# A change to a kernel

A Trainium2 kernel in raw Bass. Each change is traced through the code before it is run; then its result is given, and at the end why.

## The inputs

From the reference program:

~~~python
kernel_name = 'mk_vit_tower_postln_d2_tok_img1024_r4_d6d796'
~~~

The reference program's inputs, by name, type and shape:

~~~text
x: float32 [16, 96, 96, 3]
L0_tok_W_proj: float32 [256, 768]
L0_tok_b_proj: float32 [256]
L0_tok_pos_emb: float32 [36, 256]
L0_attn_Wq: float32 [256, 256]
L0_attn_Wk: float32 [64, 256]
L0_attn_Wv: float32 [64, 256]
L0_attn_W1: float32 [1024, 256]
L0_attn_W2: float32 [256, 1024]
L0_ffn_fast_b: float32 [16, 16]
L0_ffn_w_fc: float32 [1024, 256]
L0_ffn_w_proj: float32 [256, 1024]
L0_ffn_u: float32 [1024, 16]
L0_ffn_v: float32 [16, 256]
L0_ffn_gate: float32 []
L1_attn_Wqkv: float32 [256, 768]
L1_attn_Wout: float32 [256, 256]
L1_ffn_ln_w: float32 [256]
L1_ffn_ln_b: float32 [256]
L1_ffn_router_w: float32 [256, 8]
L1_ffn_gate_w: float32 [8, 256, 512]
L1_ffn_up_w: float32 [8, 256, 512]
L1_ffn_down_w: float32 [8, 512, 256]
L1_ffn_sh_gate: float32 [256, 512]
L1_ffn_sh_up: float32 [256, 512]
L1_ffn_sh_down: float32 [512, 256]
~~~

## The kernel

This version passes the check below. Parts that the changes do not touch are left out, as marked.

~~~python
from contextlib import ExitStack
import numpy as np
import concourse.bass as bass
from concourse import mybir
ALU = mybir.AluOpType
ACT = mybir.ActivationFunctionType
F32 = mybir.dt.float32
F32R = mybir.dt.float32r
BF16 = mybir.dt.bfloat16
I32 = mybir.dt.int32
AX = mybir.AxisListType
P = 128
IMAGES = 16
SEQ = 36
# ... lines 15 to 17 left out
D = 256
# ... lines 19 to 22 left out
HC = HID // P
# ... lines 24 to 30 left out
INNER = 512
IC = INNER // P
EW = 2 * DC * INNER + IC * D
# ... lines 34 to 38 left out
SETS = 4
# ... lines 40 to 46 left out
for _name, _n in (("ident", P), ("cos", SEQ), ("sin", SEQ), ("odd", 2), ("causal", SEQ), ("iota", EXPERTS),
# ... lines 48 to 51 left out
def program(nc, patches, w_patch, patch_bias, pos, qkv0, w1, w2, w_fc, w_proj, u, v, fast_b, gate, qkv1, w_out,
            ln_w, ln_b, ln_w_row, ln_b_row, router, experts, shared, consts, out):
    ctx = ExitStack()
    with ctx:
        def sb(name, shape, dt=F32):
            return ctx.enter_context(nc.sbuf_tensor(name, shape, dt))
        def sem(name):
            return ctx.enter_context(nc.semaphore(name))
# ... lines 60 to 77 left out
        fc_nat = sh[:, 0:HC * D].rearrange("p (a b) -> p a b", a=HC)
# ... lines 79 to 104 left out
        soft = sb("soft", [P, 2, 32, 64])
# ... lines 106 to 129 left out
        def const(name):
            a, n = CONST[name]
            return cst[:, a:a + n]
        ident, ones = const("ident"), const("ones")
        fc_scale, proj_scale = sm(HC), sm(DC)
        fc_half, fc_nhalf, proj_half, proj_nhalf = sm(HC), sm(HC), sm(DC), sm(DC)
        fc_rs = sm(HC)
        smax, srec = sm(32), sm(32)
# ... lines 138 to 148 left out
        sflat = soft[:, :, :, :].rearrange("p a b c -> p (a b c)")
        slot_x = sflat[:, 0:SLOTS * ROW].rearrange("p (a b) -> p a b", a=SLOTS)
        xsT = sflat[:, SLOTS * ROW:SLOTS * ROW + 2 * DC * SLOT].rearrange("p (n c t) -> p n c t", n=2, c=DC)
        shmid = big[:, 0:IC * TOK].rearrange("p (a b) -> p a b", a=IC)
        _b = IC * TOK
        mids = big[:, _b:_b + 2 * INNER].rearrange("p (n a) -> p n a", n=2)
        hmT = oT[:, :, :].rearrange("p a b -> p (a b)")[:, 0:2 * INNER].rearrange("p (n c t) -> p n c t", n=2, c=IC)
# ... lines 156 to 168 left out
        ps = ctx.enter_context(nc.psum_tensor("ps", [P, 8, 512], F32))
        def bank(i):
            return ps[:, i, :]
        L = {n: sem("in_" + n) for n in (
            "patches0", "patches1", "patches2", "patches3", "patches4", "patches5", "wp0", "wp1", "wp2",
            "wp3", "wp4", "wp5", "bias", "small", "consts", "qkv0",
            "w1", "w2", "fc", "proj", "qkv1", "wo", "shared")}
        in_ex = [sem(f"in_ex{e}") for e in range(EXPERTS)]
        dve_step = sem("dve_step")
        embedded = sem("embedded")
        h_ready = sem("h_ready")
        pads_zero = sem("pads_zero")
        qk_done = sem("qk_done")
        w_grouped = sem("w_grouped")
        raw_out = sem("raw_out")
        swapped = sem("swapped")
        cos_done = sem("cos_done")
        sin_done = sem("sin_done")
        roped = sem("roped")
        v_again = sem("v_again")
        k_roped = sem("k_roped")
        k_ready = sem("k_ready")
        k_ready2 = sem("k_ready2")
# ... lines 192 to 197 stand in the diff
        o_norm = sem("o_norm")
        o_half = sem("o_half")
        up_done = sem("up_done")
        up_act = sem("up_act")
        relu_ready = sem("relu_ready")
        hi_ready = sem("hi_ready")
        sq_ready = sem("sq_ready")
        x_hi_ready = sem("x_hi_ready")
        x_lo_ready = sem("x_lo_ready")
        t_hi_ready = sem("t_hi_ready")
        t_lo_ready = sem("t_lo_ready")
        u_zero = sem("u_zero")
        fb_ready = sem("fb_ready")
        fb_zero = sem("fb_zero")
        mid_ready = sem("mid_ready")
        down_done = sem("down_done")
        x_ready = sem("x_ready")
        tm_done = sem("tm_done")
# ... lines 216 to 252 left out
        base_ld = [sem(f"base_ld{s}") for s in range(SLOTS)]
        half_set = sem("half_set")
        q4_ready = sem("q4_ready")
        ratio_ready = sem("ratio_ready")
        max_ready = sem("max_ready")
        ohot_ready = sem("ohot_ready")
        score_ready = sem("score_ready")
        xe_times, xe_plus = sem("xe_times"), sem("xe_plus")
        in_rows = sem("in_rows")
        ids_set = sem("ids_set")
        yidx_ready = sem("yidx_ready")
        shdown_done, base_ready = sem("shdown_done"), sem("base_ready")
        def model(n, H):
            return 4 + 2 * H if n < 2 else 6 * H
        def normed(n, H):
            return 4 + 2 * H if n < 2 else 2 + 2 * H
        def shared_bank(t):
            return (2, 4, 6, 3, 5, 7)[t]
        def up_bank(i, g):
# ... lines 272 to 277 stand in the diff
            return 0 if part else 5
        def cols(H):
            return slice(H * HALF, (H + 1) * HALF)
        def chunks_of(n):
            return 3 if n < 2 else 4
        def raw_at(n):
            return 3 * n if n < 2 else 6 + 4 * (n - 2)
        def raw_bank(n, i):
            return (5 + i) if n == 1 else i
        block = ctx.enter_context(nc.Block())
        def keys(layer, H):
            c = DC if layer else 1
            return raws[H][:, 2 * HALF:(2 + c) * HALF].rearrange("p (c t) -> p c t", c=c)
        ring = {}
        for _layer in range(2):
            _steps = [("v", _layer, _s) for _s in range(SETS if _layer else 1)]
            for _s in range(SETS):
                _n = SETS * _layer + _s
                _steps += [("p", _n, r) for r in range(4)]
                _steps += [("v", 0, 1)] if _n == 1 else []
                _steps += [("o", _n - 1)] if _s else []
            _steps.append(("o", SETS * _layer + SETS - 1))
            for _step in _steps:
                ring[_step] = len(ring)
        def ring_bank(*step):
            return 4 + ring[step] % 2
        def values_at(n):
            return ring[("v", n // SETS, n % SETS if n >= SETS else n // 2)] + 1
# ... lines 306 to 308 left out
        def _(sp):
# ... lines 310 to 323 left out
            sp.dma_start(fc_nat, w_fc).then_inc(L["fc"], 16)
            sp.dma_start(w1_sb[:], w1).then_inc(L["w1"], 16)
            sp.wait_ge(o_done, SETS)
# ... lines 327 to 330 left out
            for e in (0, 1, None, 2, 6, 7, 3, 4, 5):
                if e is None:
                    sp.wait_ge(tern_done, 4)
                    sp.dma_start(sh[:], shared).then_inc(L["shared"], 16)
                    continue
# ... lines 336 to 339 left out
                if e == 3:
                    sp.wait_ge(o_done, 2 * SETS)
# ... lines 342 to 355 left out
        def _(pool):
# ... lines 357 to 359 left out
            nc.gpsimd.memset(soft[:, :, :, SEQ:64].rearrange("p n h j -> p (n h) j"), 0.0).then_inc(vb_zero, 1)
# ... lines 361 to 371 left out
            nc.gpsimd.tensor_copy(mask_bf[:, P:P + SEQ], const("causal")).then_inc(mask_ready, 1)
# ... lines 373 to 378 left out
            pool.wait_ge(o_done, SETS)
# ... lines 380 to 382 left out
            nc.gpsimd.tensor_copy(fb4[:, :, 0:RANK],
                                  fb_sb[:, :].unsqueeze(1).to_broadcast([RANK, 4, RANK])).then_inc(fb_ready, 1)
# ... lines 385 to 417 left out
            pool.wait_ge(o_done, 2 * SETS)
# ... lines 419 to 421 left out
            pool.wait_ge(ring_full, ring[("o", 2 * SETS - 1)] + 1)
# ... lines 423 to 428 left out
            for t in range(NT):
# ... lines 430 to 433 left out
                nc.gpsimd.tensor_tensor(xe[0:TILE, t, 0:D], xe[0:TILE, t, 0:D], rows_wb[0:TILE, D:2 * D],
                                        ALU.add).then_inc(xe_plus, 1)
# ... lines 436 to 459 left out
        def _(act):
# ... lines 461 to 466 left out
            def v_in_grouped(H):
                if H == 0:
                    act.wait_ge(v_ones, 2)
                act.wait_ge(ring_full, ring[("v", 0, H)] + 1)
                for q in range(2):
                    for hh in range(2):
# ... lines 473 to 475 left out
                        last = nc.scalar.activation(dst[:, :, :, hh, :],
                                                    src.unsqueeze(2).to_broadcast([SEQ, 16, 2, HD]), ACT.Copy)
                last.then_inc(ring_free, 1)
            def v_in(s):
                if s == 0:
                    act.wait_ge(v_ones, 4)
                act.wait_ge(ring_full, ring[("v", 1, s)] + 1)
# ... lines 483 to 489 left out
            def softmax_exp(n):
                for h in range(2):
                    act.wait_ge(s_sub, 2 * n + h + 1)
                    x = soft[:, n % 2, 16 * h:16 * h + 16, 0:SEQ]
                    nc.scalar.activation(x, x, ACT.Exp).then_inc(s_exp, 1)
            def weights_in(n):
                for r in range(4):
                    act.wait_ge(ring_full, ring[("p", n, r)] + 1)
# ... lines 498 to 501 left out
            def heads_out(n):
                s = n % SETS
                act.wait_ge(ring_full, ring[("o", n)] + 1)
# ... lines 505 to 507 left out
            def keys_in(layer, H):
                act.wait_ge(k_roped, 2 * layer + H + 1)
                c = DC if layer else 1
                nc.scalar.activation(k2[:, 0:c, 1, cols(H)], keys(layer, H), ACT.Copy,
                                     scale=const("odd")[:, 1:2]).then_inc(k_ready2, 1)
# ... lines 513 to 516 left out
            def attention(layer):
                n0 = SETS * layer
                rope_in(layer, 0)
                if layer == 0:
# ... lines 521 to 523 left out
                    softmax_exp(n0)
                else:
# ... lines 526 to 530 left out
                    softmax_exp(n0)
                    v_in(3)
                weights_in(n0)
                softmax_exp(n0 + 1)
                if layer:
                    keys_in(1, 1)
                weights_in(n0 + 1)
# ... lines 538 to 540 left out
                heads_out(n0)
                softmax_exp(n0 + 2)
                weights_in(n0 + 2)
                heads_out(n0 + 1)
                softmax_exp(n0 + 3)
# ... lines 546 to 548 left out
                weights_in(n0 + 3)
                heads_out(n0 + 2)
# ... lines 551 to 561 left out
            heads_out(SETS - 1)
# ... lines 563 to 593 left out
            for i in range(2 * HC):
# ... lines 595 to 597 left out
                nc.scalar.activation(relus[:, i % 4, :], ps[:, i % 4, 0:HALF], ACT.Relu,
                                     scale=fc_scale[:, i % HC:i % HC + 1]).then_inc(relu_ready, 1)
# ... lines 600 to 607 left out
            heads_out(2 * SETS - 1)
            def shared_tanh(i):
                act.wait_ge(up_done, 4 * HC + 2 * i + 1)
                nc.scalar.activation(shmid[:, i % IC, cols(i // IC)], ps[:, up_bank(i, 0), 0:HALF], ACT.Tanh,
# ... lines 612 to 620 left out
            nc.scalar.activation(score[0:TILE, :], lmax[0:TILE, :], ACT.Tanh, scale=0.5).then_inc(score_t, 1)
            act.wait_ge(score_ready, 1)
            shared_tanh(2)
            experts_rows(0)
            shared_tanh(3)
            experts_rows(1)
            shared_tanh(4)
            experts_rows(2)
            for i in range(5, 2 * IC):
                shared_tanh(i)
            def tokens_out(s):
                act.wait_ge(xs_done, s + 1)
                if s >= 2:
                    act.wait_ge(gu_done, s - 1)
                nc.scalar.activation(xsT[:, s % 2, :, :], bank(0)[:, 0:2 * SLOT].rearrange("p (c t) -> p c t", c=DC),
                                     ACT.Copy).then_inc(xs_out, 1)
            def gate_tanh(s):
                act.wait_ge(gu_done, s + 1)
                if s >= 2:
# ... lines 640 to 647 stand in the diff
                n = IC // halves(s)
                for part in range(halves(s)):
                    act.wait_ge(hmT_done, s + part + 1)
                    nc.scalar.activation(hmT[:, s % 2, part * n:(part + 1) * n, :],
                                         bank(middle_bank(part))[:, 0:n * P].rearrange("p (c t) -> p c t", c=n),
                                         ACT.Copy).then_inc(hmT_out, 1)
                if s + 1 < SLOTS:
                    gate_tanh(s + 1)
                if s + 2 < SLOTS:
                    tokens_out(s + 2)
        @block.vector
        def _(dve):
            chain = [0]
            def link(ins):
                chain[0] += 1
                ins.then_inc(dve_step, 1)
                dve.wait_ge(dve_step, chain[0])
            V = nc.vector
            def embedding(H, m):
                dve.wait_ge(embedded, 2 * H + m + 1)
                V.scalar_tensor_tensor(
                    hT[:, m, cols(H)].rearrange("p (b t) -> p b t", t=SEQ),
                    ps[:, 4 + 2 * H + m, 0:HALF].rearrange("p (b t) -> p b t", t=SEQ), pbias[:, m:m + 1],
                    pos_sb[:, m, :].unsqueeze(1).to_broadcast([P, 8, SEQ]), ALU.add, ALU.add).then_inc(h_ready, 1)
# ... lines 672 to 675 left out
            def ternary_scale(nat, half, nhalf, scale, name):
                dve.wait_ge(L[name], 16)
                link(V.tensor_reduce(scale, nat, AX.X, ALU.add, apply_absolute_value=True))
                link(V.tensor_scalar(scale, scale, 1.0 / nat.shape[2], 1e-5, ALU.mult, ALU.max))
                V.tensor_scalar(half, scale, 0.5, None, ALU.mult)
                link(V.tensor_scalar(nhalf, scale, -0.5, None, ALU.mult))
            def ternary(nat, half, nhalf, b, scratch_read):
# ... lines 683 to 689 left out
                V.scalar_tensor_tensor(nat[:, b, :], nat[:, b, :], half[:, b:b + 1], scratch,
                                       ALU.is_gt, ALU.subtract).then_inc(tern_ready, 1)
# ... lines 692 to 699 left out
            def rope_sin(n):
# ... lines 701 to 704 left out
                V.tensor_tensor(s4, s4, const("sin").unsqueeze(1).to_broadcast([P, a, SEQ]),
                                ALU.mult).then_inc(sin_done, 1)
            def rope_cos(n):
                a = chunks_of(n) * 8
                r4 = raws[n % 2][:, 0:a * SEQ].rearrange("p (a t) -> p a t", t=SEQ)
                V.tensor_tensor(r4, r4, const("cos").unsqueeze(1).to_broadcast([P, a, SEQ]),
                                ALU.mult).then_inc(cos_done, 1)
            def rope_add(n):
                raw = raws[n % 2]
                dve.wait_ge(sin_done, n + 1)
                dve.wait_ge(cos_done, n + 1)
                w = chunks_of(n) * HALF
                k = raw[:, 2 * HALF:w]
                V.tensor_tensor(k, k, swp[:, 2 * HALF:w], ALU.add).then_inc(k_roped, 1)
                if n == 2:
                    dve.wait_ge(down_done, 8)
                V.tensor_tensor(qT[:, :, cols(n % 2)], raw[:, 0:2 * HALF].rearrange("p (a t) -> p a t", a=2),
                                swp[:, 0:2 * HALF].rearrange("p (a t) -> p a t", a=2), ALU.add).then_inc(roped, 1)
                dve.wait_ge(k_roped, n + 1)
            def rope_k(layer, H):
                c = DC if layer else 1
                V.tensor_scalar(k2[:, 0:c, 0, cols(H)], keys(layer, H), const("odd")[:, 0:1], None,
# ... lines 727 to 732 stand in the diff
                    dve.wait_ge(ring_full, ring[("p", n - 2, 3)] + 1)
                if n == 0:
                    dve.wait_ge(vb_zero, 2)
                for h in range(2):
                    part = slice(16 * h, 16 * h + 16)
                    V.tensor_tensor(soft[:, n % 2, part, 0:SEQ].rearrange("p (g h) j -> p g h j", g=2),
                                    ps[:, 2 * h:2 * h + 2, 0:8 * SEQ].rearrange("p g (h j) -> p g h j", j=SEQ),
                                    smax[:, part].rearrange("p (g h) -> p g h", g=2).unsqueeze(3).to_broadcast(
                                        [P, 2, 8, SEQ]), ALU.subtract).then_inc(s_sub, 1)
            def scores_norm(n):
                o17 = ps[:, 6:8, 0:16 * (HD + 1)].rearrange("p r (h d) -> p r h d", d=HD + 1)
                dve.wait_ge(o_done, n + 1)
                link(V.reciprocal(srec.rearrange("p (r h) -> p r h", r=2).unsqueeze(3), o17[:, :, :, HD:HD + 1]))
                if n >= 2:
                    dve.wait_ge(ring_full, ring[("o", n - 2)] + 1)
                whole = srec.rearrange("p (r h) -> p r h", r=2).unsqueeze(3).to_broadcast([P, 2, 16, HD])
                into = osb[:, n % 2, :, :].rearrange("p r (h d) -> p r h d", d=HD)
                if n == 2 * SETS - 1:
# ... lines 751 to 754 left out
            def attention(layer):
                n, n0 = 2 * layer, SETS * layer
                rope_swap(n)
                rope_sin(n)
                if layer == 0:
                    embedding(1, 0)
                rope_cos(n)
                rope_add(n)
                rope_k(layer, 0)
                if layer == 0:
                    embedding(1, 1)
                    scores_max(n0)
                    rope_swap(n + 1)
                else:
                    rope_swap(n + 1)
                    scores_max(n0)
                rope_sin(n + 1)
                scores_max(n0 + 1)
                rope_cos(n + 1)
                rope_add(n + 1)
                rope_k(layer, 1)
# ... lines 776 to 786 stand in the diff
                    first_gate(1)
                    fc_block(3)
                    first_gate(2)
                    first_gate(3)
                    fc_block(4)
                else:
                    residual(2, 0)
                    moments_twice(0)
                scores_norm(n0 + 3)
            def fc_block(b):
                ternary(fc_nat, fc_half, fc_nhalf, b, b - 1)
            def first_gate(i):
                dve.wait_ge(up_act, i + 1)
                m = mid[:, i % HC, cols(i // HC)]
                V.scalar_tensor_tensor(m, m, 1.0, ps[:, i % 4, 0:HALF], ALU.add, ALU.mult).then_inc(mid_ready, 1)
            def residual(n, H, scale=None):
                for m in range(2):
                    dve.wait_ge(down_done, 4 * n + 2 * H + m + 1)
                    s = 1.0 if scale is None else scale(m)
                    V.scalar_tensor_tensor(xT[:, m, cols(H)], ps[:, model(n, H) + m, 0:HALF], s, hT[:, m, cols(H)],
                                           ALU.mult, ALU.add).then_inc(x_ready, 1)
            def moments(src, n, twice=False):
# ... lines 809 to 814 left out
                if twice:
                    link(V.tensor_scalar(veps2[0:TILE, :], mv[0:TILE, 1:2 * TH:2], 1.0 + EPS, EPS * EPS, ALU.mult,
                                         ALU.add))
                V.tensor_scalar(veps[0:TILE, :], mv[0:TILE, 1:2 * TH:2], EPS, None, ALU.add).then_inc(var_ready, 1)
            def normalize(dst, src, t):
                return V.tensor_scalar(dst, src, mv[0:TILE, 2 * t:2 * t + 1], rstd[0:TILE, t:t + 1],
                                       ALU.subtract, ALU.mult)
# ... lines 822 to 847 left out
            def norm_twice(H):
                dve.wait_ge(o_done, 2 * SETS)
                dve.wait_ge(rstd2_ready, H + 1)
                for t in range(TH):
                    last = V.tensor_scalar(xn[0:TILE, TH * H + t, :], rows_of(2, H, t), mv[0:TILE, 2 * t:2 * t + 1],
                                           rstd2[0:TILE, t:t + 1], ALU.subtract, ALU.mult)
# ... lines 854 to 858 left out
            def x_low(H):
                for m in range(2):
                    dve.wait_ge(x_hi_ready, 2 * H + m + 1)
                    V.tensor_tensor(x_lo[:, m, cols(H)], ps[:, 4 + 2 * H + m, 0:HALF],
                                    x_hi[:, m, cols(H)].bitcast(F32), ALU.subtract).then_inc(x_lo_ready, 1)
            def t_low(H):
                dve.wait_ge(t_hi_ready, H + 1)
                for g in (1, 3):
                    rows = slice(32 * g, 32 * g + 32)
                    V.tensor_tensor(t4[rows, cols(H)], ps[rows, 5 + 2 * H, 0:HALF], t4[rows, cols(H)].bitcast(F32),
                                    ALU.subtract).then_inc(t_lo_ready, 1)
            def square_low(i):
                dve.wait_ge(hi_ready, i + 1)
                dve.wait_ge(sq_ready, i + 1)
                r = (slice(None), i % HC, cols(i // HC))
                V.tensor_tensor(r_lo[r], squares[:, i % 4, :], r_hi[r].bitcast(F32),
                                ALU.subtract).then_inc(mid_ready, 1)
# ... lines 876 to 881 left out
            ternary_scale(proj_nat, proj_half, proj_nhalf, proj_scale, "proj")
            for b in range(DC):
                ternary(proj_nat, proj_half, proj_nhalf, b, HC + b)
            link(V.reciprocal(fc_rs, fc_scale))
            link(V.tensor_scalar(fc_rs, fc_rs, gate_sb[:, 0:1], None, ALU.mult))
            link(V.tensor_tensor(u_sb[:], u_sb[:], fc_rs.unsqueeze(2).to_broadcast([P, HC, RANK]), ALU.mult))
            dve.wait_ge(u_zero, 1)
            B4 = [P, HC, 2, RANK]
            whole = u_sb[:, :, :].unsqueeze(2).to_broadcast(B4)
            u_hi, u_lo = u4[:, :, 0:2, 0:RANK].bitcast(F32R), u4[:, :, 2:4, 0:RANK].bitcast(F32R)
            link(V.tensor_copy(u_hi, whole))
            V.tensor_tensor(u_lo, whole, u4[:, :, 0:2, 0:RANK], ALU.subtract).then_inc(u_ready, 1)
# ... lines 894 to 916 left out
            def shared_gate(i):
                dve.wait_ge(sh_act, i + 1)
                m = shmid[:, i % IC, cols(i // IC)]
                link(V.scalar_tensor_tensor(m, m, 1.0, ps[:, up_bank(i, 0), 0:HALF], ALU.add, ALU.mult))
                dve.wait_ge(up_done, 4 * HC + 2 * i + 2)
                V.scalar_tensor_tensor(m, m, 0.5, ps[:, up_bank(i, 1), 0:HALF], ALU.mult,
                                       ALU.mult).then_inc(mid_ready, 1)
            def experts_input(H):
                for m in range(2):
                    dve.wait_ge(fm_done, 8 + 2 * H + m + 1)
                    V.tensor_scalar(hT[:, m, cols(H)], ps[:, third(H, m), 0:HALF], lnw[:, m:m + 1],
                                    lnb[:, m:m + 1], ALU.mult, ALU.add).then_inc(h_ready, 1)
# ... lines 929 to 932 left out
            norm_twice(1)
            shared_gate(0)
            experts_input(1)
            shared_gate(1)
            T8 = [TILE, NT, EXPERTS]
            def t8(a):
                return a[0:TILE, :].rearrange("p (t e) -> p t e", e=EXPERTS)
            iota = const("iota")[0:TILE, :].unsqueeze(1).to_broadcast(T8)
            logits = ps[0:TILE, 3, 0:NT * EXPERTS].rearrange("p (t e) -> p t e", e=EXPERTS)
            dve.wait_ge(route_done, 2)
            V.tensor_reduce(lmax[0:TILE, :], logits, AX.X, ALU.max).then_inc(max_ready, 1)
            dve.wait_ge(max_ready, 1)
            link(V.tensor_tensor(t8(gt8), logits, lmax[0:TILE, :].unsqueeze(2).to_broadcast(T8), ALU.is_lt))
            link(V.scalar_tensor_tensor(t8(gt8), t8(gt8), float(EXPERTS), iota, ALU.mult, ALU.add))
            link(V.tensor_reduce(eidx[0:TILE, :], t8(gt8), AX.X, ALU.min))
            V.tensor_tensor(t8(ohot), iota, eidx[0:TILE, :].unsqueeze(2).to_broadcast(T8),
                            ALU.is_equal).then_inc(ohot_ready, 1)
            V.tensor_scalar(here1[0:TILE, :], eidx[0:TILE, :], float(SLOT), float(PART), ALU.mult, ALU.add)
            V.tensor_scalar(here2[0:TILE, :], eidx[0:TILE, :], float(SLOT), float(PART + SLOT), ALU.mult, ALU.add)
# ... lines 952 to 957 stand in the diff
            cnt = ps[:, 5, NT * EXPERTS:(NT + 1) * EXPERTS]
            w8 = wk[:, 0:EXPERTS * STEPS].rearrange("p (e k) -> p e k", k=STEPS)
            link(V.tensor_tensor(w8, cnt.unsqueeze(2).to_broadcast([P, EXPERTS, STEPS]),
                                 const("steps").unsqueeze(1).to_broadcast([P, EXPERTS, STEPS]), ALU.is_gt))
            link(V.tensor_reduce(nslot, w8, AX.X, ALU.add))
            w8 = wk[:, 0:EXPERTS * EXPERTS].rearrange("p (e k) -> p e k", k=EXPERTS)
            link(V.tensor_tensor(w8, nslot.unsqueeze(1).to_broadcast([P, EXPERTS, EXPERTS]),
                                 const("before").rearrange("p (e k) -> p e k", k=EXPERTS), ALU.mult))
            V.tensor_tensor(tmp8[0:TILE, :], ps[0:TILE, 5, 0:NT * EXPERTS], ohot[0:TILE, :], ALU.mult)
            link(V.tensor_reduce(sstart, w8, AX.X, ALU.add))
            V.tensor_tensor(t8(lg), ohot8, sstart[0:TILE, :].unsqueeze(1).to_broadcast(T8), ALU.mult)
            link(V.tensor_reduce(rank[0:TILE, :], t8(tmp8), AX.X, ALU.add))
            V.tensor_reduce(first[0:TILE, :], t8(lg), AX.X, ALU.add)
            w6 = wk[0:TILE, 0:NT * STEPS].rearrange("p (t k) -> p t k", k=STEPS)
            link(V.tensor_tensor(w6, rank[0:TILE, :].unsqueeze(2).to_broadcast([TILE, NT, STEPS]),
                                 const("steps")[0:TILE, :].unsqueeze(1).to_broadcast([TILE, NT, STEPS]), ALU.is_ge))
            V.tensor_tensor(here1[0:TILE, :], here1[0:TILE, :], rank[0:TILE, :], ALU.add)
            link(V.tensor_reduce(npart[0:TILE, :], w6, AX.X, ALU.add))
            V.scalar_tensor_tensor(first[0:TILE, :], first[0:TILE, :], float(SLOT), here2[0:TILE, :], ALU.mult,
                                   ALU.subtract)
            link(V.scalar_tensor_tensor(posf[0:TILE, :], npart[0:TILE, :], float(PART), here1[0:TILE, :], ALU.mult,
# ... lines 979 to 991 stand in the diff
                V.scalar_tensor_tensor(tm[0:TILE, t, :], xn[0:TILE, t, :], ratio[0:TILE, t:t + 1],
                                       ps[0:TILE, shared_bank(t), 0:D], ALU.mult, ALU.add).then_inc(base_ready, 1)
            dve.wait_ge(ratio_ready, 2)
            for t in range(NT):
                base(t)
            def slot_rows():
                for s in range(SLOTS):
                    dve.wait_ge(slot_ld[s], 16)
                back = slot_x[:, :, D:ROW].rearrange("p s o -> p (s o)")
                link(V.scalar_tensor_tensor(ids8, back, float(TOK), const("slot"), ALU.is_ge, ALU.mult))
                V.tensor_scalar(bidx[:, :], back, float(TOK - 1), None, ALU.min)
                V.scalar_tensor_tensor(yidx[:, :], ids8, float(SLOT), back, ALU.mult,
                                       ALU.add).then_inc(yidx_ready, 1)
            def slot_norm(s):
                y = yrow[:, s, :]
                dve.wait_ge(base_ld[s], 16)
                dve.wait_ge(y_done, s + 1)
                V.tensor_tensor(y, bank(6)[:, 0:D], y, ALU.add).then_inc(y_sum, 1)
# ... lines 1010 to 1013 left out
                V.tensor_scalar(var, var, EPS, None, ALU.add).then_inc(y_var, 1)
                dve.wait_ge(y_rstd, s + 1)
                V.tensor_scalar(y, y, ymv[:, 2 * s:2 * s + 1], yrstd[:, s:s + 1], ALU.subtract,
                                ALU.mult).then_inc(y_fin, 1)
            slot_rows()
            for s in range(SLOTS):
                dve.wait_ge(th_done, s + 1)
                h = mids[:, s % 2, :]
                for part in range(halves(s)):
                    at = slice(part * INNER // halves(s), (part + 1) * INNER // halves(s))
                    V.scalar_tensor_tensor(h[:, at], h[:, at], 1.0, bank(1 + 2 * (s % 2))[:, at], ALU.add,
                                           ALU.mult).then_inc(gated, 1)
                    dve.wait_ge(gated, s + part + 1)
                    V.scalar_tensor_tensor(h[:, at], h[:, at], 0.5, bank(2 + 2 * (s % 2))[:, at], ALU.mult,
                                           ALU.mult).then_inc(mids_ready, 1)
                if s:
                    slot_norm(s - 1)
            slot_norm(SLOTS - 1)
        @block.tensor
        def _(pe):
            mm, tr = nc.tensor.matmul, nc.tensor.transpose
            def embed(H, m, k):
                pe.wait_ge(L[f"wp{k}"], 16)
                pe.wait_ge(L[f"patches{3 * H + k // 2}"], 16)
                last = mm(ps[:, 4 + 2 * H + m, 0:HALF], wp_sb[:, k, m * P:(m + 1) * P], pat_sb[:, k, cols(H)],
                          start=(k == 0), stop=(k == PC - 1))
                if k == PC - 1:
                    last.then_inc(embedded, 1)
            def keep_warm(n, into):
# ... lines 1043 to 1049 stand in the diff
            for k in range(2):
                embed(1, 0, k)
            def second_half():
                for k in range(2, PC):
                    embed(1, 0, k)
                for k in range(PC):
                    embed(1, 1, k)
            def projections(layer, H, w, stage):
                n = 2 * layer + H
                if n == 0:
                    pe.wait_ge(w_grouped, 3)
                pe.wait_ge(h_ready, h_at(stage, H))
                if layer and H:
                    pe.wait_ge(raw_out, raw_at(3))
                for i in range(chunks_of(n)):
                    for k in range(DC):
                        last = mm(ps[:, raw_bank(n, i), 0:HALF], w[:, k, i * P:(i + 1) * P], hT[:, k, cols(H)],
                                  start=(k == 0), stop=(k == DC - 1))
                    last.then_inc(qk_done, 1)
            def grouped_values(w, H):
# ... lines 1070 to 1073 left out
                        last = mm(ps[64 * (b % 2):64 * (b % 2) + SEQ, into, at:at + KVW],
                                  hT[:, k, SEQ * b:SEQ * b + SEQ], w[:, k, 2 * D:2 * D + KVW],
                                  start=(k == 0), stop=(k == DC - 1))
                last.then_inc(ring_full, 1)
            def ring_place(*step):
                if ring[step] >= 2:
                    pe.wait_ge(ring_free, ring[step] - 1)
                return ring_bank(*step)
            def set_values(s):
                into = ring_place("v", 1, s)
                for r in range(2):
                    for q in range(2):
                        b = 4 * s + 2 * r + q
                        for k in range(DC):
                            last = mm(ps[64 * q:64 * q + SEQ, into, r * D:(r + 1) * D],
                                      hT[:, k, SEQ * b:SEQ * b + SEQ], qkv1_sb[:, k, 2 * D:3 * D],
                                      start=(k == 0), stop=(k == DC - 1))
                last.then_inc(ring_full, 1)
            def scores(n):
# ... lines 1093 to 1099 stand in the diff
                    for c in range(DC):
                        for q in range(2):
                            b = 4 * s + 2 * r + q
                            at = (2 * r + c) * 2 * SEQ
                            for g in range(4):
                                rows = slice(32 * g, 32 * g + 32)
# ... lines 1106 to 1112 stand in the diff
                    into = bank(ring_place("p", n, r))
                    pe.wait_ge(s_exp, 2 * n + 1 + r // 2)
                    for j in range(4):
                        t = 4 * r + j
                        last = tr(into[:, j * P:(j + 1) * P],
                                  soft[:, n % 2, 2 * t:2 * t + 2, :].rearrange("p a b -> p (a b)"), ident)
                    last.then_inc(ring_full, 1)
            def values(n):
                s = n % SETS
                pe.wait_ge(p_pad, 1)
                if n:
                    pe.wait_ge(o_norm, n)
                pe.wait_ge(ring_free, max(ring[("p", n, 0)] + 1, values_at(n)))
                for g in range(4):
                    for r in range(2):
                        for c in range(DC):
                            if r and c and g < 3:
                                pe.wait_ge(ring_free, ring[("p", n, g + 1)] + 1)
                            t = 4 * g + 2 * r + c
                            h = 8 * c + 2 * g if n >= SETS else 4 * g + 2 * c
# ... lines 1133 to 1138 left out
            def heads(n):
                into = bank(ring_place("o", n))
                for r in range(2):
                    if n == 2 * SETS - 1 and r == 0:
                        pe.wait_ge(o_half, 1)
                    else:
                        pe.wait_ge(o_norm, n + 1)
                    for c in range(DC):
                        at = c * 2 * P + r * P
                        last = tr(into[:, at:at + P], osb[:, n % 2, r, c * P:(c + 1) * P], ident)
                last.then_inc(ring_full, 1)
            def attention(layer, w, stage, between, before_last, in_last=None):
                n0 = SETS * layer
# ... lines 1152 to 1166 left out
                scores(n0)
                if layer:
                    set_values(3)
                else:
                    projections(0, 1, w, stage)
                scores(n0 + 1)
                if layer == 0:
                    pe.wait_ge(raw_out, raw_at(2))
                weights(n0)
                values(n0)
                weights(n0 + 1)
                if layer == 0:
                    grouped_values(qkv0_sb, 1)
                pe.wait_ge(roped, 2 * layer + 2)
                pe.wait_ge(k_ready, 2 * layer + 2)
                pe.wait_ge(k_ready2, 2 * layer + 2)
                scores(n0 + 2)
                heads(n0)
                values(n0 + 1)
                scores(n0 + 3)
                weights(n0 + 2)
                heads(n0 + 1)
# ... lines 1189 to 1198 stand in the diff
                        if m == 0:
                            wait(k)
                        last = mm(ps[:, model(n, H) + m, 0:HALF], w[:, k, m * P:(m + 1) * P], src[:, k, cols(H)],
                                  start=(k == 0), stop=(k == depth - 1))
                    last.then_inc(down_done, 1)
            def token_major(n, H):
                pe.wait_ge(x_ready, 4 * n + 2 * H + 2)
                for t in range(TH):
                    for m in range(2):
                        at = (t % 2) * D + m * P
                        last = tr(ps[0:TILE, model(n, H) + t // 2, at:at + P],
                                  xT[:, m, H * HALF + t * TILE:H * HALF + (t + 1) * TILE], ident)
                last.then_inc(tm_done, 1)
            def back(n, H, src):
                for m in range(2):
                    for t in range(TH):
                        last = tr(ps[:, third(H, m) if n == 2 else normed(n, H) + m, t * TILE:(t + 1) * TILE],
                                  src[0:TILE, TH * H + t, m * P:(m + 1) * P], ident[0:TILE, 0:TILE])
                    last.then_inc(fm_done, 1)
# ... lines 1218 to 1226 left out
            def first_chunks():
                pe.wait_ge(L["w1"], 16)
                pe.wait_ge(ring_free, ring[("o", 1)] + 1)
                pe.wait_ge(s_sub, 2 * SETS)
# ... lines 1231 to 1235 left out
            heads(SETS - 1)
            pe.wait_ge(mid_ready, HC - 2)
            for s in range(2, SETS):
                pe.wait_ge(ring_free, ring[("o", s)] + 1)
                for m in range(2):
# ... lines 1241 to 1243 left out
                    if s == SETS - 1:
# ... lines 1245 to 1258 left out
            def transpose_ternary(r):
# ... lines 1260 to 1264 left out
                for j in range(4):
                    if r < 4:
                        k, m = r // 2, 4 * (r % 2) + j
                        src = fc_nat[:, m, k * P:(k + 1) * P]
# ... lines 1269 to 1333 left out
            down_part(0, 1)
            for i in range(HC, 2 * HC):
                fc_part(i)
                u_part(i)
                if i < 2 * HC - 2:
                    down_part(0, i - HC + 2)
            token_major(1, 0)
            for k in range(HC):
                down_part(1, k)
            pe.wait_ge(tm_ready, 3)
            back(1, 0, tm)
            token_major(1, 1)
            def second_half_back():
                pe.wait_ge(tm_ready, 4)
                back(1, 1, tm)
            pe.wait_ge(L["qkv1"], 16)
            def first_half_out():
                pe.wait_ge(L["wo"], 16)
                pe.wait_ge(ring_free, ring[("o", SETS + 1)] + 1)
# ... lines 1353 to 1360 stand in the diff
                    for k in range(DC):
                        last = mm(ps[:, model(2, 1) + m, of], wo_sb[:, k, m * P:(m + 1) * P],
                                  oT[:, k, s * 4 * SEQ:(s + 1) * 4 * SEQ], start=(k == 0), stop=(k == DC - 1))
                    if s == SETS - 1:
                        last.then_inc(down_done, 1)
            pe.wait_ge(xn_ready, 1)
            back(2, 0, xn)
            token_major(2, 1)
            def shared_up(i):
                H, m = i // IC, i % IC
                pe.wait_ge(h_ready, h_at(3, H))
                if i >= 2:
                    pe.wait_ge(mid_ready, 4 * HC + i - 1)
                for g, at in ((0, GATE0), (1, UP0)):
                    for k in range(DC):
                        last = mm(ps[:, up_bank(i, g), 0:HALF],
                                  sh[:, at + k * INNER + m * P:at + k * INNER + (m + 1) * P], hT[:, k, cols(H)],
                                  start=(k == 0), stop=(k == DC - 1))
                    last.then_inc(up_done, 1)
            def shared_down(t):
                for k in range(IC):
                    last = mm(ps[0:TILE, shared_bank(t), 0:D], shmid[:, k, t * TILE:(t + 1) * TILE],
                              sh[:, DOWN0 + k * D:DOWN0 + (k + 1) * D], start=(k == 0), stop=(k == IC - 1))
# ... lines 1384 to 1404 left out
            mm(ps[0:TILE, 5, 0:NT * EXPERTS], const("tri")[0:TILE, :], ohot[0:TILE, :], start=True, stop=False)
# ... lines 1406 to 1409 left out
            for i in range(4, 2 * IC):
                shared_up(i)
            pe.wait_ge(mid_ready, 4 * HC + IC)
# ... lines 1413 to 1415 left out
            pe.wait_ge(mid_ready, 4 * HC + 2 * IC)
# ... lines 1417 to 1428 left out
            def slot_up(s, part):
                steps = [(g, at, k) for g, at in ((0, GATE0), (1, UP0)) for k in range(DC)]
                if part == 0:
# ... lines 1432 to 1444 left out
                if part:
                    last.then_inc(gu_done, 1)
            def slot_middle(s):
                if s:
                    pe.wait_ge(hmT_out, s)
                n = IC // halves(s)
                for part in range(halves(s)):
                    pe.wait_ge(mids_ready, s + part + 1)
                    for c in range(n):
                        at = (part * n + c) * P
                        last = tr(bank(middle_bank(part))[:, c * P:(c + 1) * P], mids[:, s % 2, at:at + P], ident)
                    last.then_inc(hmT_done, 1)
            def slot_down(s):
                if s:
                    pe.wait_ge(y_sum, s)
                for k in range(IC):
                    if k % (IC // halves(s)) == 0:
                        pe.wait_ge(hmT_out, s + 1 + k // (IC // halves(s)))
                    begin = DOWN0 + k * D
                    mm(bank(6)[0:PART, 0:D], hmT[:, s % 2, k, 0:PART], ex[:, bass.ds(expert[s] * EW + begin, D)],
                       start=(k == 0), stop=(k == IC - 1))
                    last = mm(bank(6)[PART:SLOT, 0:D], hmT[:, s % 2, k, PART:SLOT],
                              ex[:, s * EW + begin:s * EW + begin + D], start=(k == 0), stop=(k == IC - 1))
# ... lines 1468 to 1486 left out
def constants():
# ... lines 1488 to 1498 left out
    put("causal", np.where(np.arange(SEQ)[None, :] <= p % 64, 0.0, -1e30))
# ... lines 1500 to 1507 left out
def kernel(x, L0_tok_W_proj, L0_tok_b_proj, L0_tok_pos_emb, L0_attn_Wq, L0_attn_Wk, L0_attn_Wv, L0_attn_W1,
# ... lines 1509 to 1515 left out
    def heads(w):
        return np.repeat(a(w).reshape(4, HD, D), 4, axis=0).reshape(D, D).T
# ... lines 1518 to 1520 left out
    rows = {
# ... lines 1522 to 1525 left out
        "qkv0": chunked(np.concatenate([a(L0_attn_Wq).T, heads(L0_attn_Wk), a(L0_attn_Wv).T], axis=1)),
# ... lines 1527 to 1556 left out
~~~

## The check

Each version is built for the chip and then run in the instruction-level simulator with its race detector on. The run must end, and the outputs must be finite and agree with the reference within bounds. A version can fail by a data race, a semaphore race, a deadlock, NaN or inf, wrong values, a read of memory that it has not written, or a refusal by the build. The simulator fills memory that was never written with NaN and refuses most reads of bytes that still belong to an earlier tile.

## Change 1, to the kernel above

~~~diff
--- before.py
+++ after.py
@@ -192,6 +192,7 @@
         s_done = sem("s_done")
         s_sub = sem("s_sub")
         s_exp = sem("s_exp")
+        s_masked, s_max = sem("s_masked"), sem("s_max")
         ring_full = sem("ring_full")
         ring_free = sem("ring_free")
         o_done = sem("o_done")
@@ -272,6 +273,10 @@
             return (4 if i == 1 else 6 if i % 2 else 0) + g
         def third(H, m):
             return 2 + m if H == 0 else (2, 6)[m]
+        def masked_out(n):
+            return n % SETS >= 2
+        def masked_sets(n):
+            return sum(masked_out(i) for i in range(n))
         def halves(s):
             return 2 if s == SLOTS - 1 else 1
         def middle_bank(part):
@@ -640,8 +645,8 @@
                     act.wait_ge(hmT_done, s - 1)
                 nc.scalar.activation(mids[:, s % 2, :], bank(1 + 2 * (s % 2)), ACT.Tanh, scale=0.5).then_inc(th_done, 1)
             tokens_out(0)
+            tokens_out(1)
             gate_tanh(0)
-            tokens_out(1)
             for s in range(SLOTS):
                 if s >= 2:
                     act.wait_ge(y_done, s - 1)
@@ -727,6 +732,23 @@
                                 ALU.mult).then_inc(k_ready, 1)
             def scores_max(n):
                 dve.wait_ge(s_done, n + 1)
+                if masked_out(n):
+                    dve.wait_ge(ring_full, ring[("p", n - 2, 3)] + 1)
+                    causal = const("causal").unsqueeze(1).unsqueeze(1).to_broadcast([P, 2, 8, SEQ])
+                    done = 2 * masked_sets(n)
+                    for h in range(2):
+                        V.tensor_tensor(soft[:, n % 2, 16 * h:16 * h + 16, 0:SEQ].rearrange("p (g h) j -> p g h j", g=2),
+                                        ps[:, 2 * h:2 * h + 2, 0:8 * SEQ].rearrange("p g (h j) -> p g h j", j=SEQ),
+                                        causal, ALU.add).then_inc(s_masked, 1)
+                    for h in range(2):
+                        part = slice(16 * h, 16 * h + 16)
+                        x = soft[:, n % 2, part, 0:SEQ]
+                        dve.wait_ge(s_masked, done + h + 1)
+                        V.tensor_reduce(smax[:, part], x, AX.X, ALU.max).then_inc(s_max, 1)
+                        dve.wait_ge(s_max, done + h + 1)
+                        V.tensor_tensor(x, x, smax[:, part].unsqueeze(2).to_broadcast([P, 16, SEQ]),
+                                        ALU.subtract).then_inc(s_sub, 1)
+                    return
                 link(V.tensor_reduce(smax.rearrange("p (g h) -> p g h", g=4),
                                      ps[:, 0:4, 0:8 * SEQ].rearrange("p g (h j) -> p g h j", j=SEQ), AX.X, ALU.max))
                 if n >= 2:
@@ -776,11 +798,10 @@
                 scores_norm(n0)
                 scores_max(n0 + 2)
                 scores_norm(n0 + 1)
-                if layer == 0:
-                    ternary_scale(fc_nat, fc_half, fc_nhalf, fc_scale, "fc")
                 scores_max(n0 + 3)
                 scores_norm(n0 + 2)
                 if layer == 0:
+                    ternary_scale(fc_nat, fc_half, fc_nhalf, fc_scale, "fc")
                     for b in range(3):
                         fc_block(b)
                     first_gate(0)
@@ -952,6 +973,7 @@
             dve.wait_ge(score_t, 1)
             V.tensor_scalar(score[0:TILE, :], score[0:TILE, :], 1.0, 0.5, ALU.add, ALU.mult).then_inc(score_ready, 1)
             shared_gate(2)
+            shared_gate(3)
             dve.wait_ge(route_done, 3)
             dve.wait_ge(ohot_ready, 1)
             ohot8 = t8(ohot)
@@ -979,13 +1001,14 @@
                                         ALU.add))
             link(V.scalar_tensor_tensor(first[0:TILE, :], npart[0:TILE, :], 1.0, first[0:TILE, :], ALU.min, ALU.mult))
             V.tensor_tensor(posi[0:TILE, :], posf[0:TILE, :], first[0:TILE, :], ALU.add).then_inc(pos_ready, 1)
+            shared_gate(4)
             link(V.tensor_tensor(send, sstart, nslot, ALU.add))
             ws = wk[:, :].rearrange("p (s e) -> p s e", e=EXPERTS)
             link(V.tensor_tensor(ws, const("slot").unsqueeze(2).to_broadcast([P, SLOTS, EXPERTS]),
                                  send.unsqueeze(1).to_broadcast([P, SLOTS, EXPERTS]), ALU.is_ge))
             link(V.tensor_reduce(eslot, ws, AX.X, ALU.add))
             V.tensor_scalar(eint[:, :], eslot, float(EXPERTS - 1), None, ALU.min).then_inc(pos_ready, 1)
-            for i in range(3, 2 * IC):
+            for i in range(5, 2 * IC):
                 shared_gate(i)
             def base(t):
                 dve.wait_ge(shdown_done, t + 1)
@@ -1043,7 +1066,8 @@
                 for j in range(n):
                     mm(bank(into), blank[:, 0:P], blank[:], start=True, stop=True)
             pe.wait_ge(blank_zero, 1)
-            keep_warm(8, 0)
+            for i in range(4):
+                keep_warm(2, i)
             for k in range(PC):
                 for m in range(DC):
                     embed(0, m, k)
@@ -1093,7 +1117,12 @@
                 s = n % SETS
                 for g in range(4):
                     if n % SETS and g % 2 == 0:
-                        pe.wait_ge(s_sub, 2 * n - 1 + g // 2)
+                        if masked_out(n - 1):
+                            pe.wait_ge(s_masked, 2 * masked_sets(n - 1) + 1 + g // 2)
+                        else:
+                            pe.wait_ge(s_sub, 2 * n - 1 + g // 2)
+                    if masked_out(n):
+                        continue
                     mm(ps[:, g, 0:8 * SEQ], mask_bf[:, 0:P],
                        mask_bf[:, P:P + SEQ].unsqueeze(1).to_broadcast([P, 8, SEQ]), start=True, stop=False)
                 for r in range(2):
@@ -1106,7 +1135,7 @@
                                 last = mm(ps[64 * q:64 * q + SEQ, g, at:at + 2 * SEQ],
                                           qT[rows, c, SEQ * b:SEQ * b + SEQ],
                                           k2[rows, c if n >= SETS else 0, :, SEQ * b:SEQ * b + SEQ],
-                                          start=False, stop=(r == 1 and c == 1))
+                                          start=masked_out(n), stop=masked_out(n) or (r == 1 and c == 1))
                 last.then_inc(s_done, 1)
             def weights(n):
                 for r in range(4):
@@ -1189,10 +1218,10 @@
                 values(n0 + 2)
                 before_last()
                 weights(n0 + 3)
+                heads(n0 + 2)
                 if in_last:
                     in_last()
                 values(n0 + 3)
-                heads(n0 + 2)
             def down(n, H, w, src, depth, wait, chunks=(0, 1)):
                 for m in chunks:
                     for k in range(depth):
@@ -1353,8 +1382,9 @@
                 pe.wait_ge(s_sub, 4 * SETS)
                 down(2, 0, wo_sb, oT, DC, lambda k: None)
             attention(1, qkv1_sb, 2, second_half_back, first_half_out, lambda: token_major(2, 0))
-            heads(2 * SETS - 1)
             for s in range(2, SETS):
+                if s == SETS - 1:
+                    heads(2 * SETS - 1)
                 pe.wait_ge(ring_free, ring[("o", SETS + s)] + 1)
                 of = slice((s - 2) * 4 * SEQ, (s - 1) * 4 * SEQ)
                 for m in range(DC):
~~~

### Trace

1. The diff, hunk by hunk.
 - New semaphores `s_masked`, `s_max`; helpers `masked_out(n)` (n%4 in {2,3}) and `masked_sets(n)`.
 - ACT tail: `tokens_out(1)` moves ahead of `gate_tanh(0)` (bank 0, `xsT`, `xs_out`, `th_done`).
 - DVE `scores_max`: masked sets add `causal`, reduce and subtract in `soft` (banks 0-3, `smax`, `s_sub`).
 - DVE `attention`: `ternary_scale(fc)` moves after `scores_norm(n0 + 2)`.
 - DVE routing: `shared_gate(3)` and `shared_gate(4)` move earlier; the tail loop starts at 5.
 - PE warm-up: eight matmuls spread over banks 0-3.
 - PE `scores`: masked sets skip the mask matmul, use `start=True`, and the waits change.
 - PE `attention`: `heads(n0 + 2)` moves before `in_last()` and `values(n0 + 3)`.
 - PE after layer 1: `heads(2 * SETS - 1)` moves into the output-projection loop, at s = 3.

2. Semaphore counts. `masked_sets` gives 0, 1, 2, 3 for n = 2, 3, 6, 7. DVE raises `s_masked` to 1,2 / 3,4 / 5,6 / 7,8 and waits for `done + h + 1`, the same numbers. PE in `scores(3)` waits for 1 and 2, in `scores(7)` for 5 and 6: set n-1's reads of banks 0,1 then 2,3. For n = 2, `2 * n - 1 + g // 2` gives `s_sub` 3 and 4, the counts of set 1. `s_sub` still rises by two per set, so `softmax_exp` and the waits for `2 * SETS` and `4 * SETS` agree. One engine raises each new semaphore.

3. Do masked sets read stale PSUM? Each matmul writes rows `64 * q:64 * q + SEQ`, so rows 36-63 and 100-127 keep older bytes, while DVE reads all 128. In n = 1 and n = 5 the mask matmul wrote all 128 partitions, columns 0-287, of banks 0-3, and `projections(0, 1)` uses banks 5-7. The leftovers are finite, and `causal` is 0 on those rows. Each (r, c, q, g) region gets one matmul, so `start=True` loses no sum; the Trainium skill says it clears bits over a bank and its quadrants, not data. Row tile g stays in bank g.

4. In `soft`, slot n%2: the wait on `ring[("p", n - 2, 3)] + 1` covers the transposes of set n-2. Reduce waits on the add, subtract on the reduce. The add has one PSUM and one SBUF input, legal for VectorE. `smax` is rewritten only after a linked reciprocal in the preceding `scores_norm`, later in the queue than the old subtract. Closed.

5. `ternary_scale(fc)` still precedes `fc_block(0)`, the first printed use of its halves, and `chain` counts at build time. The warm-up writes banks 0-3 before `projections` and `scores` use them, on the same engine; embedding uses banks 4-7.

6. Can `shared_gate(3)` block DVE for ever? It needs `sh_act` 4 and `up_done` from `shared_up(3)`, which needs `mid_ready` for gates 0 and 1, already issued. ACT needs `score_ready`, raised before; the body of `experts_rows` is left out. `shared_gate(4)` needs `shared_up(4)`, which needs gates 0-2. Do freed waits let PE reach bank 5 while `cnt` is read? `shared_up(5)` uses banks 6,7 and `shared_up(6)` banks 0,1; `shared_up(7)` waits for gate 5, after those reads. No conflict in the printed lines.

7. `tokens_out(1)` before `gate_tanh(0)` needs `xs_done` 2. The PE slot code that raises it is left out, so the printed lines show no cycle.

8. `heads(n0 + 2)` earlier: the ring puts ("o", n0+2) after the four ("p", n0+3, r), and it still follows `weights(n0 + 3)`. ACT has `weights_in(n0 + 3)` then `heads_out(n0 + 2)`. It waits for `o_norm` n0+3, from `scores_norm(n0 + 2)`, which needs only `values(n0 + 2)`. No cycle. `values(n0 + 3)` waits for that same `o_norm` count anyway.

9. `heads(7)` inside the loop. What did its old position order? It waits for `o_half` 1 and `o_norm` 8, so the old loop began after DVE had finished `scores_norm(7)`. Now at s = 2 PE performs only `pe.wait_ge(ring_free, ring[("o", SETS + s)] + 1)`, for ("o", 6), then matmuls into `ps[:, model(2, 1) + m, of]`. `model(2, 1)` is 6 * 1 = 6, so m = 0, 1 means banks 6 and 7, columns 0-143.

10. Who else uses those banks? `o17 = ps[:, 6:8, 0:16 * (HD + 1)]`: `scores_norm(7)` reads banks 6 and 7 from column 0, after `o_done` 8, first for the reciprocal and then for the normalisation. PE raises `o_done` 8 at the end of `values(7)`, whose successor on PE is now the s = 2 wait.

11. Does `ring_free` for ("o", 6) imply that DVE has read set 7? ACT raises it in `heads_out(6)`, which needs only `heads(6)`, issued before `values(7)` by the other move. That depends on `o_norm` 7, set 6's normalisation, not set 7's. PE's last waits in `values(7)`, `o_norm` 7 and `ring_free` up to ("p", 7, 3), also precede set 7's result. DVE must additionally do `residual(2, 0)` and `moments_twice(0)` before `scores_norm(7)`, so its read comes late. The next PE wait on `o_norm` 8 is in `heads(7)` at s = 3, after the s = 2 matmuls.

12. Could the layer-0 form hide the same thing? There `heads(SETS - 1)` still stands before its loop. In layer 1, PE's write and DVE's read of banks 6-7 have no order on any printed path; the Trainium skill adds that a TensorE write and a VectorE access to one bank and quadrant at once collide rather than stall.

13. Weighing: the masked-score path, ring order and routing counts close. The missing `o_norm` 8 before the s = 2 output projection is structural and holds on every schedule. Overwritten attention sums could follow, but the unordered PSUM accesses should be reported first. The forecast is a data race on PSUM banks 6 and 7.

Verdict before the run: it fails with a data race (chance of passing: 4 in 100).

### Result

The version failed with a data race.

~~~text
PsumBankConflict: PSUM bank conflict (core 0): DVE READ(ps) and the earlier PE WRITE(ps) both use PSUM bank 6, partitions 0-31, and nothing orders them: the earlier instruction is PE instruction #1126 and engine DVE is only synchronized with PE instructions through #1124.
Prior Instruction I-3000 :  PE Matmult out=[dt.float32@ps_set+3072:[[4096, 128], [1, 144]]] in=[dt.float32@oT_set+864:[[1152, 128], [1, 144]], dt.float32@wo_sb_set+256:[[512, 128], [1, 128]]] start_tensor_calc=False stop_tensor_calc=True tile_size=(128, 128) tile_position=(0, 0) 
Current Instruction I-1253 : DVE Reciprocal wait:S[o_done]>=8 out=[dt.float32@small_set+70:[[512, 128], [1, 32]]] in=[dt.float32@ps_set+3088:[[4096, 128], [512, 2], [17, 16]]]  update:S[dve_step]++1
~~~

## Trying a fix

Steps 9 to 11 found this: PE Matmult I-3000 (144 columns, bank 6) is the s = 2 projection, and DVE Reciprocal I-1253 waiting for `o_done` 8 is `scores_norm(7)`. PE must wait for `o_half` 1 and `o_norm` 8 before the loop; moved `heads(7)` can stay.

~~~diff
--- before.py
+++ after.py
@@ -1383,4 +1383,6 @@
                 down(2, 0, wo_sb, oT, DC, lambda k: None)
             attention(1, qkv1_sb, 2, second_half_back, first_half_out, lambda: token_major(2, 0))
+            pe.wait_ge(o_half, 1)
+            pe.wait_ge(o_norm, 2 * SETS)
             for s in range(2, SETS):
                 if s == SETS - 1:
~~~

The two waits are those that the old `heads(7)` performed before the loop, so both banks are read before PE writes them. `scores_norm(7)` needs only work issued before the waits, so no cycle arises, and the repeated waits in `heads(7)` change no count. The remaining risk is a fault in the later routing or slot code: `experts_rows` and PE's slot code are left out, and the moved `shared_gate` and `tokens_out` calls depend on them. A pass is likely. Chance of passing: 88 in 100.

The patched version passed the check.

The run passed: the two waits close the race, and the moved `shared_gate` and `tokens_out` calls raised no error, though no run tested them alone. The patched version was not run on a chip. It cures the fault but gives up the overlap of the s = 2 projection with set 7's normalisation. "PE must wait for `o_half` 1 and `o_norm` 8" says too much: `o_norm` 8 alone is likely enough, which rests on left-out lines of `scores_norm`.

## Why change 1 failed

Two engines that touch one PSUM bank and quadrant need an order between them, whichever columns they use. Before the change, `heads(2 * SETS - 1)` stood ahead of the loop and held back PE's next write to banks 6 and 7 after `values(7)`.

A chip would be harmed if the accesses meet or the write lands first. The Trainium skill's PSUM page says that a simultaneous access raises `PSUM_COLLISION` and corrupts reads. A write that lands first would replace columns 0-143 of sums not yet normalised (not run).

The trace in hindsight. The forecast of the trace was right, and steps 9 to 11 decided it. Step 8 is false in one phrase: `scores_norm(n0 + 2)`, "which needs only `values(n0 + 2)`". The code also has `dve.wait_ge(ring_full, ring[("o", n - 2)] + 1)` and queues `scores_max(n0 + 3)` ahead; both are fed by earlier PE work, so no cycle follows.

Step 11's "which needs only `heads(6)`" is loose in the same way: `softmax_exp(7)` and `weights_in(7)` stand ahead of it on ACT, though both precede set 7's result. That step also rests partly on the left-out body of `heads_out`, step 9's account of the old order on left-out lines of `scores_norm`, and step 10's `o_done` on left-out lines of `values`.

Steps 6 and 7 left doubts about unseen lines. The patched version keeps those changes and passes, which settles them for the simulator.

To carry over. When a PE step is moved later past writes to PSUM, list the waits inside it and check which accesses of other engines to those banks they were holding the writes behind.
